# A change to a kernel

A Trainium2 kernel in raw Bass. Each change is traced through the code before it is run; then its result is given, and at the end why.

## The inputs

From the reference program:

~~~python
kernel_name = 'mk_hybrid_d2_jaxref_r8_8602c6'
~~~

The reference program's inputs, by name, type and shape:

~~~text
L0_attn_a_x: float32 [1, 2048, 128]
L0_attn_a_Wq: float32 [128, 512]
L0_attn_a_Wk: float32 [128, 512]
L0_attn_a_Wv: float32 [128, 128]
L0_attn_a_Wg: float32 [128, 128]
L0_attn_a_Wgk1: float32 [128, 16]
L0_attn_a_Wgk2: float32 [16, 512]
L0_attn_a_bgk2: float32 [512]
L0_attn_a_Wo: float32 [128, 128]
L0_attn_a_gnw: float32 [32]
L0_attn_b_Lambda: float32 [64]
L0_attn_b_log_dt: float32 [1]
L0_attn_b_B: float32 [64, 128]
L0_attn_b_C: float32 [128, 64]
L0_attn_b_D: float32 [128]
L0_ffn_w1_w: float32 [512, 128]
L0_ffn_w1_s: float32 [512]
L0_ffn_w2_w: float32 [512, 128]
L0_ffn_w2_s: float32 [512]
L0_ffn_h1_w: float32 [512, 512]
L0_ffn_h1_s: float32 [512]
L0_ffn_h2_w: float32 [512, 512]
L0_ffn_h2_s: float32 [512]
L0_ffn_w3_w: float32 [128, 512]
L0_ffn_w3_s: float32 [128]
L1_attn_a_W_dkv: float32 [128, 32]
L1_attn_a_W_uk: float32 [32, 512]
L1_attn_a_W_uv: float32 [32, 512]
L1_attn_a_W_dq: float32 [128, 64]
L1_attn_a_W_uq: float32 [64, 512]
L1_attn_a_W_qr: float32 [64, 256]
L1_attn_a_W_kr: float32 [128, 32]
L1_attn_a_W_out: float32 [512, 128]
L1_attn_a_idx_wq: float32 [128, 256]
L1_attn_a_idx_wk: float32 [128, 64]
L1_attn_a_idx_w: float32 [4]
L1_attn_a_raw_delta: float32 [16]
L1_attn_b_W_q: float32 [128, 128]
L1_attn_b_b_q: float32 [128]
L1_attn_b_W_k: float32 [128, 128]
L1_attn_b_b_k: float32 [128]
L1_attn_b_W_v: float32 [128, 128]
L1_attn_b_b_v: float32 [128]
L1_attn_b_W_o: float32 [128, 128]
L1_attn_b_b_o: float32 [128]
L1_ffn_w_gate: int32 [384, 128]
L1_ffn_w_up: int32 [384, 128]
L1_ffn_w_down: int32 [128, 384]
~~~

## The kernel

This version passes the check below. Parts that the changes do not touch are left out, as marked.

~~~python
from contextlib import ExitStack
import numpy as np
import concourse.bass as bass
from concourse import mybir
F32 = mybir.dt.float32
F32R = mybir.dt.float32r
I32 = mybir.dt.int32
U32 = mybir.dt.uint32
ALU = mybir.AluOpType
ACT = mybir.ActivationFunctionType
P = 128
T = 2048
C = 512
NCH = T // C
# ... lines 15 to 21 stand in the diff
NIH = 4
KTOP, LW = 96, 64
JG = KTOP - LW
ROW = 2 * DR + DC
SCALE = (DH + DR) ** -0.5
GQ = 16
NG = P // GQ
WIN = LW + GQ
QD = P // JG
# ... lines 31 to 92 left out
class Steps:
    def __init__(self, eng, sem):
        self.eng, self.sem, self.base, self.loop, self.k = eng, sem, 0, 0, 0
    def enter(self, i, per):
        self.loop, self.k = i * per, 0
    def leave(self, per, times):
        assert self.k == per, (self.k, per)
        self.base, self.loop, self.k = self.base + per * times, 0, 0
    def did(self, ins):
        self.k += 1
        ins.then_inc(self.sem, 1)
        self.eng.wait_ge(self.sem, self.base + self.loop + self.k)
def hybrid_kernel(nc, d, out):
    with ExitStack() as ctx:
        def sem(name):
            return ctx.enter_context(nc.semaphore(name))
# ... lines 109 to 113 left out
        bank = [bank2[i // 2][:, (i % 2) * C:(i % 2) * C + C] for i in range(8)]
# ... lines 115 to 126 left out
        eps_col, one_col = cols[:, 0:1], cols[:, 1:2]
# ... lines 128 to 132 left out
        Wkeys, Wdq, Wqr1, Wqr2 = (load(n) for n in ("Wkeys", "Wdq", "Wqr1", "Wqr2"))
# ... lines 134 to 136 left out
        ARENA_LO, ARENA_HI = 25664, 5760
# ... lines 138 to 141 left out
        at = [0]
        def part(*shape, parts=P):
            n = int(np.prod(shape))
            hi = at[0] >= ARENA_LO
            a0 = at[0] - hi * ARENA_LO
            assert a0 + n <= (ARENA_HI if hi else ARENA_LO), (at[0], n)
            v = arenas[hi][0:parts, a0:a0 + n]
            at[0] += n
            if len(shape) == 2:
                v = v.rearrange("p (a b) -> p a b", a=shape[0])
            return v
# ... lines 153 to 169 left out
        at[0] = ARENA_LO
        w1r, w2r, w3r = over("w1r", [HID], F32R), over("w2r", [HID], F32R), over("w3r", [NM, P], F32R)
        h1r, h2r = over("h1r", [NM, HID], F32R), over("h2r", [NM, HID], F32R)
        at[0] = LAYER
# ... lines 174 to 177 left out
        a_exp, a_dt, a_neg, a_dec, carry = (over("ssm_" + n, [8], parts=64)[:, 0:1] for n in
                                            ("exp_lam", "dt", "neg_log", "decay", "carry"))
        keep, states = over("ssm_keep", [C], parts=64), over("ssm_state_sb", [T], parts=64)
        at[0] = LAYER
        KL, ki = part(T, parts=ROW), part(T)
        qi = part(2, T)
        Muv = part(NH, P, parts=DC)
        TOPK = at[0]
# ... lines 186 to 199 stand in the diff
        top8 = part(JG)
        idx_f = part(JG)
        G = [part(P // 4, ROW) for _ in range(2)]
        QL_in, QG_in = part(NH, P, parts=ROW), part(NH, P, parts=ROW)
        QL, QG = part(NG, P, parts=ROW), part(NG, P, parts=ROW)
        Vloc = [part(NG, DC, parts=WIN) for _ in range(2)]
        GR = [part(4, ROW) for _ in range(2)]
        GT = [part(C, parts=ROW) for _ in range(2)]
# ... lines 208 to 210 left out
        PTl = [part(P, parts=WIN) for _ in range(2)]
        mx, nb, ssum, rsum = (part(2) for _ in range(4))
        OT = [part(NH, P, parts=DC) for _ in range(2)]
        at[0] = ARENA_LO
        decay_row = part(T)
        at[0] = LAYER
# ... lines 217 to 225 left out
        key_table = dram("key_table", (T, ROW))
        q_rot = {n: dram("q_" + n, (2, P, T)) for n in ("l", "g")}
        q_lat = dram("q_lat", (NH * DC, T))
        (s_tab, s_gla, s_ssm, s_ffn, s_tk, s_lin, s_int) = (
            sem("loaded_" + n) for n in ("tables", "gla", "ssm", "ffn", "topk", "lin", "int"))
        x_loaded, x_ready = sem("x_loaded"), sem("x_ready")
        ln_centered, ln_squared, ln_var, ln_sd, ln_diag, ln_inv, ln_applied = (
            sem("ln_" + n) for n in ("centered", "squared", "var", "sd", "diagonal", "inverse_spread", "applied"))
        dve_step, act_step, pool_step, pe_step = sem("dve_step"), sem("act_step"), sem("pool_step"), sem("pe_step")
        LOADS = {
            s_tab: ["ident", "center", "mean_col", "ones", "cols"],
            s_gla: ["gWv", "gWg", "gWo", "Wgk1", "Wgk2", "bgk2", "gnw", "mean_head", "gla_mask", "scan_keep"],
            s_ffn: ["w1", "w2", "h1", "h2", "w3", "w1s", "w2s", "h1s", "h2s", "w3s"],
            s_ssm: ["lam", "log_dt", "sBT", "sCT", "sD"],
            s_tk: ["Wkeys", "Wdq", "Wqr1", "Wqr2", "Wiq", "Wik", "iw", "rank_rope", "score_mask",
                   "score_mask_first", "index_mask", "index_mask_first"],
# ... lines 242 to 245 left out
        (g_nb, g_r, g_rs, g_z, g_rect, g_ln, g_G, g_xs, g_v, g_vts, g_proj, g_exp, g_qk, g_A, g_AT, g_kT, g_kTs,
         g_dS, g_S, g_Su, g_o, g_out, g_gp, g_gate, g_osq, g_oms, g_osd, g_on, g_y) = (
            sem("gla_" + n) for n in (
# ... lines 249 to 251 left out
                "read_out", "read_out_copied", "gate_projected", "gate_ready", "squared", "mean_sq", "rms",
                "normed", "projected_out"))
        (f_w, f_x_hi, f_x, f_up, f_silu, f_gated, f_gated_hi, f_a, f_hid, f_gelu, f_lo, f_down) = (
            sem("ffn_" + n) for n in (
                "weights_rounded", "x_hi", "x_split", "up", "silu", "gated", "gated_hi", "gated_split", "hidden",
# ... lines 257 to 268 stand in the diff
        q_loaded, a_q = sem("queries_loaded"), sem("queries_regrouped")
        v_loaded = [sem(f"local_values_loaded{b}") for b in range(2)]
        (a_rot, a_gt, a_gts, a_s, a_max, a_exp_s, a_pt, a_pts, a_pv, a_pn, a_otc, a_y, a_x) = (
            sem("attn_" + n) for n in (
# ... lines 273 to 275 left out
        (l_q, l_qr, l_qf, l_kv, l_lk, l_lv, l_KV, l_W, l_nd, l_num, l_rden, l_cols, l_rt, l_o, l_y, l_in) = (
            sem("lin_" + n) for n in (
                "q", "q_relu", "q_features", "kv", "k_features", "values", "keys_x_values", "weights_ready", "num_den",
                "num_copied", "den_inverse", "den_columns", "den_spread", "normed", "projected", "decay_loaded"))
        (n_w, n_x_hi, n_x, n_up, n_silu, n_gated, n_gated_hi, n_a, n_down) = (
            sem("int_" + n) for n in ("weights_ready", "x_hi", "x_split", "up", "silu", "gated", "gated_hi",
                                      "gated_split", "down"))
        stored = sem("stored")
        ATTN_LAG = NG
# ... lines 285 to 316 left out
        def regroups(s):
            i, at_ = divmod(s - ATTN_LAG, NG)
# ... lines 319 to 322 left out
        L_GLA, L_FFN0, L_SSM, L_FFN1, L_TOPK, L_INT0, L_LIN, L_INT1 = range(8)
        def chunk(a, c):
            return a[:, bass.ds(c * C, C)]
        block = ctx.enter_context(nc.Block())
        @block.sync
        def _(sp):
            sp.dma_start(x[:, :], d["xT"]).then_inc(x_loaded, 16)
            for s, names in LOADS.items():
                for n in names:
                    sp.dma_start(LOAD[n][:], d[n]).then_inc(s, 16)
                if s is s_gla:
                    sp.dma_start(gWq, d["gWq"]).then_inc(s, 16)
                    sp.dma_start(gWk, d["gWk"]).then_inc(s, 16)
            for n, dst in (("gate_i", gate_i), ("up_i", up_i), ("down_i", down_i)):
                sp.dma_start(dst[:], d[n]).then_inc(s_int, 16)
# ... lines 338 to 360 stand in the diff
                    sp.wait_ge(a_q, 4 * i)
                half = DR // 2
                for dst, n in ((QL_in, "l"), (QG_in, "g")):
                    for r in range(4):
                        src = q_rot[n][r % 2][:, i * P:(i + 1) * P].rearrange("(h f) t -> f h t", f=half)
                        sp.dma_start(dst[r * half:(r + 1) * half], src).then_inc(q_loaded, 16)
                    src = q_lat[:, i * P:(i + 1) * P].rearrange("(h c) t -> c h t", c=DC)
                    sp.dma_start(dst[2 * DR:ROW], src).then_inc(q_loaded, 16)
                if i >= 2:
                    sp.wait_ge(a_pv, NG * (i - 1))
                for g in range(NG):
                    s0 = max(i * P + g * GQ - LW, 0)
                    sp.dma_start(Vloc[b][:, g, :], key_table[s0:s0 + WIN, 2 * DR:ROW]).then_inc(v_loaded[b], 16)
            sp.wait_ge(x_ready, 4 * L_INT0 + 4)
            sp.dma_start(decay_row, d["decay_row"]).then_inc(l_in, 16)
            with sp.Fori(0, NCH) as c:
                sp.wait_ge(x_ready, 4 * L_INT1 + 5 + c)
                sp.dma_start(chunk(out, c), chunk(x, c)).then_inc(stored, 16)
# ... lines 379 to 392 stand in the diff
                if i >= 2:
                    pool.wait_ge(a_pv, NG * (i - 1))
                for q in range(P // 4):
                    pool.indirect_dma_start(
                        out=G[b][:, q, :], out_offset=None, in_=key_table,
                        in_offset=bass.IndirectOffsetOnAxis(ap=idx_T[:, i, q:q + 1], axis=0),
                    ).then_inc(gathered[b][q // 4], 16)
        @block.tensor
        def _(pe):
            def mm(out_, lhsT, rhs, start=True, stop=True, **kw):
                return pe.matmul(out_, lhsT, rhs, start=start, stop=stop, **kw)
            def ln_center(k, r):
                for u in range(2):
                    n = 4 * k + r * 2 + u
                    pe.wait_ge(x_ready, n + 1)
# ... lines 408 to 424 left out
            def gla():
                pe.wait_ge(s_gla, N_GLA + 32)
                with pe.Fori(0, NCH) as c:
                    pe.wait_ge(ln_applied, LN0 + 4 * L_GLA + 1 + c)
                    pe.wait_ge(g_rect, GH * c + 1)
                    mm(bank[0][0:16, :], Wgk1[:], chunk(xn, c)).then_inc(g_r, 1)
                    pe.wait_ge(g_rs, c + 1)
                    for h in range(GH):
                        pe.wait_ge(g_rect, GH * c + h + 1)
                        mm(bank[h], Wgk2[:, h * GDK:(h + 1) * GDK], r_sb).then_inc(g_z, 1)
                pe.wait_ge(g_rect, GH * NCH + GH)
# ... lines 436 to 486 left out
                with pe.Fori(0, 2) as r:
                    for u in range(2):
                        c = 2 * r + u
                        pe.wait_ge(g_gate, c + 1)
                        mm(bank[u], gWg[:], chunk(xn, c)).then_inc(g_gp, 1)
                with pe.Fori(0, 2) as r:
# ... lines 493 to 495 left out
                    for u in range(2):
                        pe.wait_ge(g_on, 2 * r + u + 1)
                        mm(bank[u], gWo[:], chunk(oT, 2 * r + u)).then_inc(g_y, 1)
            def ffn(layer, k):
                pe.wait_ge(f_w, 5)
                for r in range(2):
                    R = 2 * k + r
                    pe.wait_ge(x_ready, 4 * layer + 4 + 2 * r)
# ... lines 504 to 542 left out
            def ssm():
                pe.wait_ge(s_ssm, N_SSM)
                with pe.Fori(0, NCH) as c:
                    pe.wait_ge(ln_applied, LN0 + 4 * L_SSM + 1 + c)
                    pe.wait_ge(x_ready, 4 * L_SSM + 4 + c)
                    mm(bank[0][0:64, :], sBT[:], chunk(xn, c)).then_inc(ss_u, 1)
                    pe.wait_ge(ss_x, c + 1)
                    mm(bank[1], sCT[:], chunk(states, c)).then_inc(ss_y, 1)
            def topk_setup():
                pe.wait_ge(s_tk, N_TK)
                pe.wait_ge(t_w, 64)
                pe.wait_ge(x_ready, 4 * L_TOPK + 4)
                for h in range(NH):
                    last = mm(bank[0][0:DCQ, h * DC:(h + 1) * DC], WuqT[:, h, :], WukT[:, h, :])
                for h in range(NH):
                    last = mm(bank[1 + h // 4][0:DC, (h % 4) * P:(h % 4 + 1) * P], WuvT[:, h, :], Wout[:, h, :])
                last.then_inc(t_wm, 1)
# ... lines 560 to 574 stand in the diff
                    for j in range(4):
                        last = pe.transpose(bank[1][:, j * ROW:(j + 1) * ROW], raw[:, j * P:(j + 1) * P],
                                            ident[0:ROW, 0:ROW])
                    last.then_inc(t_rows, 1)
# ... lines 579 to 583 left out
            def index_scores(i, k):
# ... lines 585 to 589 left out
                mm(bank[6 + u % 2][:, 0:w], qi[lo_:lo_ + 64, h // 2, i * P:(i + 1) * P],
                   ki[lo_:lo_ + 64, s0:s0 + w]).then_inc(i_s, 1)
# ... lines 592 to 622 left out
            def values(n):
# ... lines 624 to 630 left out
                for j in range(4):
                    last = mm(o_[:, j * w:(j + 1) * w], G[b][:, g * 4 + j, 2 * DR:ROW], PTg[n % 2][:, j * w:(j + 1) * w],
                              False, True, skip_group_check=True)
                last.then_inc(a_pv, 1)
            def out_project(i):
                pe.wait_ge(a_otc, NG * (i + 1))
                bank5_free((a_x, i + 1))
                for h in range(NH):
                    last = mm(bank[5][:, 128:256], Muv[:, h, :], OT[i % 2][:, h, :], h == 0, h == NH - 1,
# ... lines 640 to 646 stand in the diff
                        rows_turn(n + 1)
                    if 0 <= n < GROUPS:
                        scores(n)
                    if 0 <= n - 2 < GROUPS:
# ... lines 651 to 662 left out
            def int_ffn(layer, k):
                pe.wait_ge(n_w, 3)
                for r in range(2):
                    R = 2 * k + r
                    ahead = (layer, 1) if r == 0 else (layer + 1, 0) if layer == L_INT0 else None
                    pe.wait_ge(x_ready, 4 * layer + 4 + 2 * r)
# ... lines 669 to 690 left out
            def linear_attention():
# ... lines 692 to 723 left out
                for r in range(2):
                    pe.wait_ge(x_ready, 4 * L_LIN + 4 + 2 * r)
# ... lines 726 to 764 left out
        def _(act):
            steps = Steps(act, act_step)
            fn = nc.scalar.activation
            def ln_square(k, r):
                for u in range(2):
                    act.wait_ge(ln_centered, 4 * k + r * 2 + u + 1)
                    fn(sq[:, u, :], bank[4 + u], ACT.Square).then_inc(ln_squared, 1)
                    fn(xn[:, (2 * r + u) * C:(2 * r + u + 1) * C], bank[4 + u], ACT.Copy)
            def ln_sqrt(k, r):
                for u in range(2):
                    act.wait_ge(ln_var, 4 * k + r * 2 + u + 1)
                    fn(sd_col[:, u, :], bank[6 + u][:, 0:C // P], ACT.Sqrt, bias=eps_col).then_inc(ln_sd, 1)
            def layer_norm(k, pairs=(0, 1)):
# ... lines 778 to 786 stand in the diff
                    act.wait_ge(g_r, c + 1)
                    fn(r_sb, bank[0][0:16, :], ACT.Copy).then_inc(g_rs, 1)
                    for h in range(GH):
                        act.wait_ge(g_z, GH * c + h + 1)
                        fn(chunk(G_all[:, h, :], c), bank[h], ACT.Abs, bias=bgk2[:, h:h + 1])
                        fn(chunk(relu_z[:, h, :], c), bank[h], ACT.Relu, scale=-1.0, bias=neg_bgk2[:, h:h + 1])\
                            .then_inc(g_rect, 1)
                    act.wait_ge(g_rect, GH * (c + 2))
                    g = G_all[:, :, bass.ds(c * C, C)]
                    steps.did(fn(g, g, ACT.Exp, scale=-1.0))
                steps.leave(NCH, 1)
                for c in range(NCH):
                    g = G_all[:, :, bass.ds(c * C, C)]
                    fn(g, g, ACT.Ln, bias=one_col).then_inc(g_ln, 1)
                def prepare(n, u, first=False):
# ... lines 802 to 806 left out
                    fn(emG, G_all[:, :, bass.ds(n * P, P)], ACT.Exp, scale=1.0 / 16).then_inc(g_exp, 1)
                def values_copy(n, u):
                    act.wait_ge(g_v, n + 1)
                    fn(vt[u], bank[2][:, 0:P], ACT.Copy).then_inc(g_vts, 1)
                def tile(i, u, first=False, last_tile=False):
# ... lines 812 to 816 left out
                    fn(kIT, bank[4].rearrange("p (h d) -> p h d", h=GH), ACT.Copy).then_inc(g_kTs, 1)
# ... lines 818 to 826 left out
                for c in range(NCH):
                    act.wait_ge(g_gp, c + 1)
                    fn(chunk(gate, c), bank[c % 2], ACT.Silu).then_inc(g_gate, 1)
                act.wait_ge(g_out, NT)
                with act.Fori(0, 2) as r:
                    for u in range(2):
                        fn(o_sq[:, u, :], chunk(oT, 2 * r + u), ACT.Square).then_inc(g_osq, 1)
                    for u in range(2):
                        act.wait_ge(g_oms, 2 * r + u + 1)
                        fn(o_sd[:, u, :], bank[2 + u], ACT.Sqrt, bias=eps_col).then_inc(g_osd, 1)
            def ffn(layer, k):
                act.wait_ge(x_ready, 4 * layer + 4)
                def x_round(r):
                    for u in range(2):
# ... lines 841 to 844 left out
                        fn(x_hi[:, u, :], xn[:, c * C:(c + 1) * C], ACT.Copy).then_inc(f_x_hi, 1)
                x_round(0)
                for r in range(2):
                    R = 2 * k + r
                    def gated_round(j):
# ... lines 850 to 852 left out
                        fn(a_hi[:, j, :], f_full[:, j % 4, :], ACT.Copy).then_inc(f_gated_hi, 1)
# ... lines 854 to 883 left out
            def ssm():
                act.wait_ge(s_ssm, N_SSM)
                act.wait_ge(x_ready, 4 * L_SSM + 4)
                fn(a_exp, lam[:], ACT.Exp)
                fn(a_dt, log_dt[:], ACT.Exp).then_inc(ss_a, 1)
                act.wait_ge(ss_a, 2)
                fn(a_dec, a_neg, ACT.Exp, scale=-1.0).then_inc(ss_a, 1)
            def topk_setup():
                act.wait_ge(t_wm, 1)
                fn(Mq, bank[0][0:DCQ, 0:NH * DC], ACT.Copy).then_inc(t_wc, 1)
                for a in range(2):
# ... lines 895 to 915 stand in the diff
                    fn(qt_sb[:, 1, :], bank[0], ACT.Copy).then_inc(t_qlats, 1)
                    act.wait_ge(t_store_k, STORES_K * (c + 1))
# ... lines 918 to 924 stand in the diff
                act.wait_ge(i_s, u + 1)
                if u >= 4:
                    act.wait_ge(i_used, u - 3)
                fn(relu[:, u % 4, 0:w], bank[6 + u % 2][:, 0:w], ACT.Relu).then_inc(i_relu, 1)
            def queries_regroup(i, pair):
# ... lines 930 to 933 left out
                for dst, src in ((QL, QL_in), (QG, QG_in)):
                    last = fn(dst[:, 2 * pair:2 * pair + 2, :].rearrange("r g (q h t) -> r (g q) h t", h=NH, t=QD),
                              src[:, :, 2 * GQ * pair:2 * GQ * (pair + 1)]
                              .rearrange("r h (q t) -> r q h t", t=QD), ACT.Copy)
                last.then_inc(a_q, 1)
            def rows_copy(n):
# ... lines 940 to 942 left out
                fn(GT[n % 2], bank[2 + n % 2][0:ROW, :], ACT.Copy).then_inc(a_gts, 1)
# ... lines 944 to 949 left out
            def probs_copy(n):
# ... lines 951 to 953 left out
                fn(PTl[n % 2], score_bank(n)[0:WIN, P:2 * P], ACT.Copy)
                fn(PTg[n % 2], score_bank(n)[:, 0:P], ACT.Copy).then_inc(a_pts, 1)
            def out_copy(n):
                i, g = n // NG, n % NG
                act.wait_ge(a_pv, n + 1)
                if n >= 2 * NG and g == 0:
                    act.wait_ge(a_y, i - 1)
                dst = OT[i % 2][:, :, g * GQ:(g + 1) * GQ].rearrange("c h (q t) -> c q h t", t=QD)
                fn(dst, score_bank(n)[0:DC, 2 * P:3 * P].rearrange("c (q h t) -> c q h t", h=NH, t=QD), ACT.Copy)\
# ... lines 963 to 968 stand in the diff
                    n = s - ATTN_LAG
                    if 0 <= n + 1 < GROUPS:
                        rows_copy(n + 1)
                    if 0 <= n - 2 < GROUPS:
# ... lines 973 to 982 left out
            def int_ffn(layer, k):
                act.wait_ge(x_ready, 4 * layer + 4)
                def x_round(r):
                    for u in range(2):
# ... lines 987 to 990 left out
                        fn(x_hi[:, u, :], xn[:, c * C:(c + 1) * C], ACT.Copy).then_inc(n_x_hi, 1)
                x_round(0)
                for r in range(2):
                    R = 2 * k + r
                    ahead = (layer, 1) if r == 0 else (layer + 1, 0) if layer == L_INT0 else None
                    def gated_round(j):
# ... lines 997 to 999 left out
                        fn(a_hi[:, j, :], f_full[:, j % 4, :], ACT.Copy).then_inc(n_gated_hi, 1)
                    for j in range(2 * NM2):
# ... lines 1002 to 1004 left out
                        fn(f_silu_sb[:, j % 2, :], bank[2 * (j % 2)], ACT.Silu, scale=INT_SCALE).then_inc(n_silu, 1)
# ... lines 1006 to 1014 left out
            def linear_attention():
                act.wait_ge(x_ready, 4 * L_LIN + 4)
                act.wait_ge(s_lin, N_LIN)
                ln_square(L_LIN, 1)
                for c in range(NCH):
# ... lines 1020 to 1022 left out
                    fn(lq[:, c % 2, :], bank[0], ACT.Relu, bias=lbq[:]).then_inc(l_qr, 1)
# ... lines 1024 to 1034 left out
                for r in range(2):
                    for u in range(2):
# ... lines 1037 to 1039 left out
                        fn(num[:, u, :], bank[u], ACT.Copy).then_inc(l_num, 1)
# ... lines 1041 to 1067 left out
        def _(dve):
# ... lines 1069 to 1091 left out
            def gla():
                dve.wait_ge(s_gla, N_GLA + 32)
                v.tensor_scalar(neg_bgk2, bgk2[:], -1.0, None, ALU.mult).then_inc(g_nb, 1)
# ... lines 1095 to 1105 left out
                def scale_qk(n, u):
# ... lines 1107 to 1109 left out
                    v.tensor_tensor(kI, heads(bank[1]), emG, ALU.mult).then_inc(g_qk, 1)
                def stage(n):
                    v.tensor_copy(xs_t, xn[:, bass.ds(n * P, P)]).then_inc(g_xs, 1)
                def read_out(n):
                    dve.wait_ge(g_o, n + 1)
                    v.tensor_copy(oT[:, bass.ds(n * P, P)], bank[3][:, 0:P]).then_inc(g_out, 1)
                def tile(i, u, first=False, last_tile=False):
# ... lines 1117 to 1122 left out
                    v.tensor_tensor(AT, heads(bank[5]), gla_mask[:].unsqueeze(1).to_broadcast([P, GH, P]),
                                    ALU.mult).then_inc(g_AT, 1)
# ... lines 1125 to 1151 left out
                with dve.Fori(0, 2) as r:
                    steps.enter(r, 4)
                    for u in range(2):
# ... lines 1155 to 1158 left out
                        dve.wait_ge(g_gate, c + 3)
                        v.scalar_tensor_tensor(chunk(oT, c), chunk(oT, c), gnw[:], chunk(gate, c), ALU.mult, ALU.mult)\
                            .then_inc(g_on, 1)
                    for u in range(2):
                        c = 2 * r + u
                        dve.wait_ge(g_y, c + 1)
                        v.tensor_tensor(chunk(x, c), chunk(x, c), bank[u], ALU.add).then_inc(x_ready, 1)
                steps.leave(4, 2)
            def ffn(layer, k):
# ... lines 1168 to 1175 left out
                for r in range(2):
# ... lines 1177 to 1181 left out
                    for j in range(2 * NM):
# ... lines 1183 to 1188 left out
                        v.scalar_tensor_tensor(f_full[:, j % 4, :], bank[2 * (j % 2) + 1], w2s[:, m:m + 1],
                                               f_silu_sb[:, j % 2, :], ALU.mult, ALU.mult).then_inc(f_gated, 1)
# ... lines 1191 to 1205 left out
                    for u in range(2):
                        c = 2 * r + u
                        dve.wait_ge(f_down, 2 * R + u + 1)
                        v.scalar_tensor_tensor(x[:, c * C:(c + 1) * C], bank[u], w3s[:], x[:, c * C:(c + 1) * C],
                                               ALU.mult, ALU.add).then_inc(x_ready, 1)
                steps.leave(steps.k, 1)
            def ssm():
                dve.wait_ge(s_ssm, N_SSM)
                dve.wait_ge(ss_a, 1)
                v.tensor_tensor(a_neg, a_exp, a_dt, ALU.mult).then_inc(ss_a, 1)
# ... lines 1216 to 1218 left out
                steps.did(v.memset(carry, 0.0))
                steps.leave(3, 1)
                with dve.Fori(0, NCH) as c:
                    steps.enter(c, 2)
                    dve.wait_ge(ss_u, c + 1)
                    v.tensor_tensor_scan(chunk(states, c), keep, bank[0][0:64, :], carry, ALU.mult, ALU.add)\
                        .then_inc(ss_x, 1)
                    dve.wait_ge(ss_x, c + 1)
                    steps.did(v.tensor_copy(carry, states[:, bass.ds(c * C + C - 1, 1)]))
                    dve.wait_ge(ln_applied, LN0 + 4 * L_SSM + 4)
                    steps.did(v.scalar_tensor_tensor(chunk(x, c), chunk(xn, c), sD[:], chunk(x, c),
                                                     ALU.mult, ALU.add))
                    dve.wait_ge(ss_y, c + 1)
# ... lines 1232 to 1266 stand in the diff
                best = top8[:, 8 * (k % N_ROUNDS):8 * (k % N_ROUNDS) + 8]
                if what == "sum":
                    s0, w, h = index_units(i)[k]
                    u = UNITS_BEFORE[i] + k
                    dve.wait_ge(i_relu, u + 1)
                    r_, s_ = relu[:, u % 4, 0:w], sc[:, s0:s0 + w]
                    if h == 0:
                        ins = v.tensor_scalar(s_, r_, iw[:, 0:1], None, ALU.mult)
                    else:
                        dve.wait_ge(i_used, u)
                        ins = v.scalar_tensor_tensor(s_, r_, iw[:, h:h + 1], s_, ALU.mult, ALU.add)
# ... lines 1278 to 1298 left out
            def rows_rotate(n):
# ... lines 1300 to 1303 left out
                v.tensor_tensor(GR[n % 2], G[i % 2][:, 4 * g:4 * g + 4, :],
                                rank_rope[:].unsqueeze(1).to_broadcast([P, 4, ROW]), ALU.mult).then_inc(a_rot, 1)
            def row_max(n):
# ... lines 1307 to 1315 left out
                v.tensor_scalar(nb[:, b:b + 1], mx[:, b:b + 1], -SCALE, None, ALU.mult).then_inc(a_max, 1)
            def probs_norm(n):
                b = n % 2
                dve.wait_ge(a_exp_s, n + 1)
                steps.did(v.reciprocal(rsum[:, b:b + 1], ssum[:, b:b + 1]))
                v.tensor_scalar(Pr[b], Pr[b], rsum[:, b:b + 1], None, ALU.mult).then_inc(a_pn, 1)
            def add_tile(i):
                dve.wait_ge(a_y, i + 1)
                xt = x[:, i * P:(i + 1) * P]
                v.tensor_tensor(xt, xt, bank[5][:, 128:256], ALU.add).then_inc(a_x, 1)
                if i % 4 == 3:
                    dve.wait_ge(a_x, i + 1)
                    v.engine_nop().then_inc(x_ready, 1)
# ... lines 1329 to 1334 stand in the diff
                    if 0 <= n + 2 < GROUPS:
                        rows_rotate(n + 2)
                    if 0 <= n - 1 < GROUPS:
                        probs_norm(n - 1)
# ... lines 1339 to 1348 left out
            def int_ffn(layer, k):
# ... lines 1350 to 1356 left out
                for r in range(2):
# ... lines 1358 to 1363 left out
                    for j in range(2 * NM2):
# ... lines 1365 to 1367 left out
                        v.scalar_tensor_tensor(f_full[:, j % 4, :], bank[2 * (j % 2) + 1], INT_SCALE,
                                               f_silu_sb[:, j % 2, :], ALU.mult, ALU.mult).then_inc(n_gated, 1)
# ... lines 1370 to 1374 left out
                    for u in range(2):
                        c = 2 * r + u
                        dve.wait_ge(n_down, 2 * R + u + 1)
                        v.scalar_tensor_tensor(x[:, c * C:(c + 1) * C], bank[u], INT_SCALE, x[:, c * C:(c + 1) * C],
                                               ALU.mult, ALU.add).then_inc(x_ready, 1)
# ... lines 1380 to 1384 left out
            def linear_attention():
# ... lines 1386 to 1389 left out
                for c in range(NCH):
                    dve.wait_ge(l_qr, c + 1)
                    v.tensor_tensor(qf[:, c * C:(c + 1) * C], lq[:, c % 2, :], decay_row[:, c * C:(c + 1) * C],
                                    ALU.mult).then_inc(l_qf, 1)
# ... lines 1394 to 1403 left out
                dve.wait_ge(l_KV, NCH)
                steps.did(v.tensor_copy(k_sum, bank[3][:, P:P + 1]))
                v.tensor_scalar(head_sums, head_cols[:], k_sum, None, ALU.mult)
                v.tensor_tensor(KVm, bank[3][:, 0:P], same_head[:], ALU.mult).then_inc(l_W, 1)
                for r in range(2):
# ... lines 1409 to 1416 left out
                    for u in range(2):
# ... lines 1418 to 1421 left out
                        v.tensor_tensor(lo[:, u, :], num[:, u, :], bank[2 + u], ALU.mult).then_inc(l_o, 1)
                    if r == 1:
                        ln_apply(L_INT1, 0)
                    for u in range(2):
                        c = 2 * r + u
                        dve.wait_ge(l_y, 2 * r + u + 1)
                        v.scalar_tensor_tensor(x[:, c * C:(c + 1) * C], bank[u], lbo[:], x[:, c * C:(c + 1) * C],
# ... lines 1429 to 1436 stand in the diff
            layer_norm(L_GLA)
            gla()
            layer_norm(L_FFN0, pairs=(0,))
            ffn(L_FFN0, 0)
# ... lines 1441 to 1444 left out
            layer_norm(L_TOPK, pairs=(1,))
# ... lines 1446 to 1501 left out
~~~

## The check

Each version is built for the chip and then run in the instruction-level simulator with its race detector on. The run must end, and the outputs must be finite and agree with the reference within bounds. A version can fail by a data race, a semaphore race, a deadlock, NaN or inf, wrong values, a read of memory that it has not written, or a refusal by the build. The simulator fills memory that was never written with NaN and refuses most reads of bytes that still belong to an earlier tile.

## Change 1, to the kernel above

~~~diff
--- before.py
+++ after.py
@@ -15,7 +15,7 @@
 NT = T // P
 EPS_LN = 1e-5
 LN0 = 2
-STORES_K, STORES_Q = 16, 96
+STORES_K, STORES_L, STORES_Q = 16, 32, 64
 EPS_LIN = 1e-6
 GH, GDK, GDV, GCHUNK = 4, 128, 32, 64
 NH, DR, DC, DCQ, DH = 8, 32, 32, 64, 64
@@ -186,14 +186,13 @@
         WuqT, WukT = part(NH, DCQ, parts=DH), part(NH, DC, parts=DH)
         WuvT, Wout = part(NH, DC, parts=DH), part(NH, P, parts=DH)
         Mq = part(NH * DC, parts=DCQ)
-        key_rope = part(C, parts=2 * DR)
-        rope_tab = part(4, C)
-        cq, raw, rows = part(C, parts=DCQ), part(C, parts=ROW), part(4, ROW)
+        rope_tab = part(4, T)
+        cq, raw = part(C, parts=DCQ), part(C, parts=ROW)
         k_abs = part(C, parts=2 * DR)
         q_abs, mu = part(2, C), part(2, C)
-        rot = part(4, C)
-        rot_t = part(2, C)
-        qt_sb = part(2, C)
+        rot_t, rot_tg = part(2, C), part(2, C)
+        at[0] = ARENA_LO
+        rot, qt_sb, key_rope, rows = part(4, C), part(2, C), part(T, parts=2 * DR), part(4, ROW)
         at[0] = TOPK
         I_s = part(2, T)
         relu = part(4, C)
@@ -257,12 +256,12 @@
                 "gelu", "gelu_split", "down"))
         ss_a, ss_u, ss_x, ss_y = (sem("ssm_" + n) for n in ("decay_ready", "inputs", "states", "outputs"))
         (t_w, t_wm, t_wc, t_wdone, t_cq, t_cqs, t_raw, t_kln, t_rawd, t_kl, t_rows, t_rowss, t_iq, t_iqs, t_qp,
-         t_qln, t_rot, t_qlat, t_qlats, t_tab) = (
+         t_qln, t_mu, t_rot, t_rotg, t_qlat, t_qlats, t_tab) = (
             sem("topk_" + n) for n in (
                 "weights", "merged", "merged_copied", "setup_done", "cq", "cq_copied", "raw_keys", "key_log",
                 "keys_ready", "local_keys", "key_rows", "key_rows_copied", "index_proj", "index_copied",
-                "query_proj", "query_log", "rotated", "q_latent", "q_latent_copied", "rope_tables"))
-        t_store_k, t_store_q = sem("topk_keys_stored"), sem("topk_queries_stored")
+                "query_proj", "query_log", "queries_positive", "rotated_window", "rotated_picked", "q_latent", "q_latent_copied", "rope_tables"))
+        t_store_k, t_store_l, t_store_q = (sem("topk_" + n + "_stored") for n in ("keys", "latents", "queries"))
         (i_s, i_relu, i_used, i_done, i_perm, i_idx) = (
             sem("index_" + n) for n in ("scores", "relu", "relu_used", "picked", "permuted", "ready"))
         gathered = [[sem(f"gathered{b}_{g}") for g in range(NG)] for b in range(2)]
@@ -338,23 +337,24 @@
             sp.wait_ge(x_ready, 4 * L_TOPK + 4)
             for n, dst in (("WuqT", WuqT), ("WukT", WukT), ("WuvT", WuvT), ("Wout", Wout)):
                 sp.dma_start(dst, d[n]).then_inc(t_w, 16)
+            for c in range(NCH):
+                for k, n in enumerate(("cos_ql", "sin_ql", "cos_qg", "sin_qg")):
+                    sp.dma_start(rope_tab[:, k, c * C:(c + 1) * C], d[n][:, c * C:(c + 1) * C]).then_inc(t_tab, 16)
+                sp.dma_start(key_rope[:, c * C:(c + 1) * C], d["key_rope"][:, c * C:(c + 1) * C]).then_inc(t_tab, 16)
             with sp.Fori(0, NCH) as c:
-                sp.wait_ge(t_rot, c + 1)
-                for k, n in enumerate(("cos_ql", "sin_ql", "cos_qg", "sin_qg")):
-                    sp.dma_start(rope_tab[:, k, :], chunk(d[n], c)).then_inc(t_tab, 16)
-                sp.dma_start(key_rope, chunk(d["key_rope"], c)).then_inc(t_tab, 16)
-                sp.wait_ge(t_rowss, c + 1)
+                sp.wait_ge(t_rowss, c + 2)
                 sp.dma_start(key_table[bass.ds(c * C, C), :].rearrange("(b p) r -> p b r", p=P), rows)\
                     .then_inc(t_store_k, 16)
                 sp.wait_ge(t_qlats, 2 * c + 2)
                 for k in range(2):
-                    sp.dma_start(chunk(q_lat[k * P:k * P + P, :], c), qt_sb[:, k, :]).then_inc(t_store_q, 16)
+                    sp.dma_start(chunk(q_lat[k * P:k * P + P, :], c), qt_sb[:, k, :]).then_inc(t_store_l, 16)
                 sp.wait_ge(t_rot, c + 2)
+                sp.wait_ge(t_rotg, c + 2)
                 for k, n in enumerate("llgg"):
                     sp.dma_start(chunk(q_rot[n][k % 2], c), rot[:, k, :]).then_inc(t_store_q, 16)
             sp.wait_ge(t_store_q, STORES_Q * (NCH + 1))
+            sp.wait_ge(t_store_l, STORES_L * (NCH + 1))
             sp.wait_ge(t_store_k, STORES_K * (NCH + 1))
-            sp.wait_ge(t_rot, NCH + 1)
             for i in range(NT):
                 b = i % 2
                 if i >= 1:
@@ -379,14 +379,30 @@
             sp.wait_ge(stored, 16 * NCH)
         @block.gpsimd
         def _(pool):
+            steps = Steps(pool, pool_step)
             pool.wait_ge(s_ffn, N_FFN)
             for dst, src in ((w1r, w1), (w2r, w2), (h1r, h1), (h2r, h2), (w3r, w3)):
                 pool.tensor_copy(dst[:], src[:]).then_inc(f_w, 1)
             pool.wait_ge(s_int, 48)
             for dst, src in ((gate_w, gate_i), (up_w, up_i), (down_w, down_i)):
                 pool.tensor_copy(dst[:], src[:]).then_inc(n_w, 1)
+            pool.wait_ge(x_ready, 4 * L_TOPK + 4)
+            for c in range(NCH):
+                pool.wait_ge(t_mu, c + 2)
+                pool.wait_ge(t_tab, 80 * (c + 1))
+                pool.wait_ge(t_store_q, STORES_Q * (c + 1))
+                cos, sin = rope_tab[:, 2, c * C:(c + 1) * C], rope_tab[:, 3, c * C:(c + 1) * C]
+                for b, (f0, f1, op) in enumerate(((cos, sin, ALU.subtract), (sin, cos, ALU.add))):
+                    steps.did(pool.tensor_tensor(rot_tg[:, 0, :], mu[:, 0, :], f0, ALU.mult))
+                    steps.did(pool.tensor_tensor(rot_tg[:, 1, :], mu[:, 1, :], f1, ALU.mult))
+                    last = pool.tensor_tensor(rot[:, 2 + b, :], rot_tg[:, 0, :], rot_tg[:, 1, :], op)
+                    if b == 0:
+                        steps.did(last)
+                last.then_inc(t_rotg, 1)
+                pool.wait_ge(t_rotg, c + 2)
             pool.wait_ge(t_store_k, STORES_K * (NCH + 1))
             pool.wait_ge(t_rot, NCH + 1)
+            pool.wait_ge(t_rowss, NCH + 1)
             for i in range(NT):
                 b = i % 2
                 pool.wait_ge(i_idx, i + 1)
@@ -560,15 +576,16 @@
                 pe.wait_ge(t_wc, 3)
                 pe.wait_ge(ln_applied, LN0 + 4 * L_TOPK + 4)
                 with pe.Fori(0, NCH) as c:
-                    pe.wait_ge(t_rot, c + 1)
+                    pe.wait_ge(t_mu, c + 1)
+                    pe.wait_ge(t_rowss, c + 1)
                     mm(bank[0][0:DCQ, :], Wdq[:], chunk(xn, c)).then_inc(t_cq, 1)
                     mm(bank[1][0:ROW, :], Wkeys[:], chunk(xn, c)).then_inc(t_raw, 1)
+                    pe.wait_ge(t_cqs, c + 1)
+                    mm(bank[5], Wqr1[:], cq)
+                    mm(bank[6], Wqr2[:], cq).then_inc(t_qp, 1)
                     mm(bank[2], Wiq[:, 0:P], chunk(xn, c))
                     mm(bank[3], Wiq[:, P:2 * P], chunk(xn, c))
                     mm(bank[4], Wik[:], chunk(xn, c)).then_inc(t_iq, 1)
-                    pe.wait_ge(t_cqs, c + 1)
-                    mm(bank[5], Wqr1[:], cq)
-                    mm(bank[6], Wqr2[:], cq).then_inc(t_qp, 1)
                     mm(bank[7], Mq[:, 0:P], cq).then_inc(t_qlat, 1)
                     mm(bank[0], Mq[:, P:2 * P], cq).then_inc(t_qlat, 1)
                     pe.wait_ge(t_rawd, c + 1)
@@ -640,7 +657,10 @@
                               skip_group_check=True)
                 last.then_inc(a_y, 1)
             def topk():
+                pe.wait_ge(t_mu, NCH + 1)
                 pe.wait_ge(t_rot, NCH + 1)
+                pe.wait_ge(t_rotg, NCH + 1)
+                pe.wait_ge(t_rowss, NCH + 1)
                 for s in range(SLOTS):
                     n = s - ATTN_LAG
                     if 0 <= n + 1 < GROUPS:
@@ -778,9 +798,6 @@
                 for r in pairs:
                     ln_square(k, r)
                     ln_sqrt(k, r)
-            def softplus_neg_abs(dst, done, parts=P):
-                steps.did(fn(dst, dst, ACT.Exp, scale=-1.0))
-                fn(dst, dst, ACT.Ln, bias=one_col[0:parts]).then_inc(done, 1)
             def gla():
                 act.wait_ge(g_nb, 1)
                 for c in range(NCH):
@@ -895,21 +912,23 @@
                     fn(Muv[:, 4 * a:4 * a + 4, :], bank[1 + a][0:DC, :].rearrange("c (h d) -> c h d", h=4),
                        ACT.Copy).then_inc(t_wc, 1)
                 with act.Fori(0, NCH) as c:
-                    steps.enter(c, 4)
+                    steps.enter(c, 2)
                     act.wait_ge(t_cq, c + 1)
                     fn(cq, bank[0][0:DCQ, :], ACT.Copy).then_inc(t_cqs, 1)
                     act.wait_ge(t_raw, c + 1)
-                    steps.did(fn(k_abs, bank[1][0:2 * DR, :], ACT.Abs))
-                    softplus_neg_abs(k_abs, t_kln, 2 * DR)
+                    fn(k_abs, bank[1][0:2 * DR, :], ACT.Abs)
+                    act.wait_ge(t_qp, c + 1)
+                    fn(q_abs[:, 0, :], bank[5], ACT.Abs)
+                    steps.did(fn(q_abs[:, 1, :], bank[6], ACT.Abs))
+                    fn(k_abs, k_abs, ACT.Exp, scale=-1.0)
+                    steps.did(fn(q_abs, q_abs, ACT.Exp, scale=-1.0))
+                    fn(k_abs, k_abs, ACT.Ln, bias=one_col[0:2 * DR]).then_inc(t_kln, 1)
+                    fn(q_abs, q_abs, ACT.Ln, bias=one_col).then_inc(t_qln, 1)
                     act.wait_ge(t_iq, c + 1)
                     fn(chunk(qi[:, 0, :], c), bank[2], ACT.Copy)
                     fn(chunk(qi[:, 1, :], c), bank[3], ACT.Copy)
                     fn(chunk(ki, c), bank[4], ACT.Copy).then_inc(t_iqs, 1)
-                    act.wait_ge(t_qp, c + 1)
-                    fn(q_abs[:, 0, :], bank[5], ACT.Abs)
-                    steps.did(fn(q_abs[:, 1, :], bank[6], ACT.Abs))
-                    softplus_neg_abs(q_abs, t_qln)
-                    act.wait_ge(t_store_q, STORES_Q * (c + 1))
+                    act.wait_ge(t_store_l, STORES_L * (c + 1))
                     act.wait_ge(t_qlat, 2 * c + 1)
                     fn(qt_sb[:, 0, :], bank[7], ACT.Copy).then_inc(t_qlats, 1)
                     act.wait_ge(t_qlat, 2 * c + 2)
@@ -918,7 +937,7 @@
                     act.wait_ge(t_rows, c + 1)
                     fn(rows, bank[1][:, 0:4 * ROW].rearrange("p (b r) -> p b r", b=4), ACT.Copy)\
                         .then_inc(t_rowss, 1)
-                steps.leave(4, NCH)
+                steps.leave(2, NCH)
             def index_relu(i, k):
                 s0, w, h = index_units(i)[k]
                 u = UNITS_BEFORE[i] + k
@@ -963,6 +982,8 @@
                     .then_inc(a_otc, 1)
             def topk():
                 act.wait_ge(t_rot, NCH + 1)
+                act.wait_ge(t_rotg, NCH + 1)
+                act.wait_ge(t_store_l, STORES_L * (NCH + 1))
                 act.wait_ge(t_store_q, STORES_Q * (NCH + 1))
                 act.wait_ge(t_store_k, STORES_K * (NCH + 1))
                 for s in range(SLOTS):
@@ -1232,35 +1253,32 @@
                     v.tensor_tensor(chunk(x, c), chunk(x, c), bank[1], ALU.add).then_inc(x_ready, 1)
                 steps.leave(2, NCH)
             def topk_setup():
-                with dve.Fori(0, NCH) as c:
-                    steps.enter(c, 13)
+                for c in range(NCH):
+                    at_ = slice(c * C, (c + 1) * C)
                     dve.wait_ge(t_kln, c + 1)
                     v.scalar_tensor_tensor(raw[0:2 * DR, :], bank[1][0:2 * DR, :], 0.0, k_abs, ALU.max, ALU.add)
                     v.tensor_copy(raw[2 * DR:ROW, :], bank[1][2 * DR:ROW, :]).then_inc(t_rawd, 1)
+                    dve.wait_ge(t_qln, c + 1)
+                    dve.wait_ge(t_rotg, c + 1)
+                    v.scalar_tensor_tensor(mu[:, 0, :], bank[5], 0.0, q_abs[:, 0, :], ALU.max, ALU.add)
+                    v.scalar_tensor_tensor(mu[:, 1, :], bank[6], 0.0, q_abs[:, 1, :], ALU.max, ALU.add)\
+                        .then_inc(t_mu, 1)
+                    dve.wait_ge(t_mu, c + 2)
                     dve.wait_ge(t_rawd, c + 1)
                     dve.wait_ge(t_tab, 80 * (c + 1))
-                    v.tensor_tensor(chunk(KL[0:2 * DR, :], c), raw[0:2 * DR, :], key_rope, ALU.mult)
-                    v.tensor_copy(chunk(KL[2 * DR:ROW, :], c), raw[2 * DR:ROW, :])
-                    dve.wait_ge(t_qln, c + 1)
-                    steps.did(v.scalar_tensor_tensor(mu[:, 0, :], bank[5], 0.0, q_abs[:, 0, :], ALU.max, ALU.add))
-                    steps.did(v.scalar_tensor_tensor(mu[:, 1, :], bank[6], 0.0, q_abs[:, 1, :], ALU.max, ALU.add))
+                    v.tensor_tensor(KL[0:2 * DR, at_], raw[0:2 * DR, :], key_rope[:, at_], ALU.mult)
+                    v.tensor_copy(KL[2 * DR:ROW, at_], raw[2 * DR:ROW, :])
                     dve.wait_ge(t_store_q, STORES_Q * (c + 1))
-                    for k in range(2):
-                        cos, sin = rope_tab[:, 2 * k, :], rope_tab[:, 2 * k + 1, :]
-                        for b, (f0, f1, op) in enumerate(((cos, sin, ALU.subtract), (sin, cos, ALU.add))):
-                            steps.did(v.tensor_tensor(rot_t[:, 0, :], mu[:, 0, :], f0, ALU.mult))
-                            steps.did(v.tensor_tensor(rot_t[:, 1, :], mu[:, 1, :], f1, ALU.mult))
-                            if k == 1 and b == 1:
-                                dve.wait_ge(t_iqs, c + 1)
-                                dve.wait_ge(t_qlats, 2 * c + 2)
-                                dve.wait_ge(t_rowss, c + 1)
-                            last = v.tensor_tensor(rot[:, 2 * k + b, :], rot_t[:, 0, :], rot_t[:, 1, :], op)
-                            if k == 1 and b == 1:
-                                last.then_inc(t_rot, 1)
-                                dve.wait_ge(t_rot, c + 2)
-                            else:
-                                steps.did(last)
-                steps.leave(13, NCH)
+                    cos, sin = rope_tab[:, 0, at_], rope_tab[:, 1, at_]
+                    for b, (f0, f1, op) in enumerate(((cos, sin, ALU.subtract), (sin, cos, ALU.add))):
+                        steps.did(v.tensor_tensor(rot_t[:, 0, :], mu[:, 0, :], f0, ALU.mult))
+                        steps.did(v.tensor_tensor(rot_t[:, 1, :], mu[:, 1, :], f1, ALU.mult))
+                        last = v.tensor_tensor(rot[:, b, :], rot_t[:, 0, :], rot_t[:, 1, :], op)
+                        if b == 0:
+                            steps.did(last)
+                    last.then_inc(t_rot, 1)
+                    dve.wait_ge(t_rot, c + 2)
+                steps.leave(steps.k, 1)
             def pick(i, what, k):
                 W = index_width(i)
                 sc = I_s[:, i % 2, 0:W]
@@ -1329,6 +1347,9 @@
             def topk():
                 dve.wait_ge(s_tk, N_TK)
                 dve.wait_ge(t_store_q, STORES_Q * (NCH + 1))
+                dve.wait_ge(t_store_l, STORES_L * (NCH + 1))
+                dve.wait_ge(t_rowss, NCH + 1)
+                dve.wait_ge(t_rotg, NCH + 1)
                 dve.wait_ge(t_store_k, STORES_K * (NCH + 1))
                 for s in range(SLOTS):
                     n = s - ATTN_LAG
@@ -1429,8 +1450,8 @@
                                                ALU.add, ALU.add).then_inc(x_ready, 1)
                 steps.leave(steps.k, 1)
             v.engine_nop().then_inc(ln_applied, LN0)
-            for s, free in ((g_rect, GH), (g_gate, 2), (t_rot, 1), (t_store_k, STORES_K), (t_store_q, STORES_Q),
-                            ):
+            for s, free in ((g_rect, GH), (g_gate, 2), (t_mu, 1), (t_rot, 1), (t_rotg, 1), (t_rowss, 1),
+                            (t_store_k, STORES_K), (t_store_l, STORES_L), (t_store_q, STORES_Q)):
                 v.engine_nop().then_inc(s, free)
             dve.wait_ge(x_loaded, 16)
             v.engine_nop().then_inc(x_ready, 4)
~~~

### Trace

1. The hunks in order.
- Constants: `STORES_Q` 96 becomes `STORES_L` 32 plus `STORES_Q` 64.
- Arena: `rope_tab` grows to `part(4, T)`, `rot_tg` is new, and `rot`, `qt_sb`, `key_rope` (now T wide) and `rows` move to the high arena.
- Semaphores: `t_mu`, `t_rotg`, `t_store_l` are added.
- SP: all table loads are issued before the chunk loop; the store waits change; the final `t_rot` wait goes.
- Pool: rotates the picked queries into `rot[:, 2:4]`, and gains a `t_rowss` wait.
- PE setup: waits `t_mu`, `t_rowss`; the banks 5/6 matmuls move ahead of banks 2 to 4.
- PE topk: more waits.
- ACT: `softplus_neg_abs` goes, key and query softplus are interleaved, steps per trip go from 4 to 2, and topk gains waits.
- DVE: a Python loop, `mu` under `t_mu`, local rotation only, more topk waits, and new credits.

2. Does the space fit? Setup after TOPK: WuqT 512, WukT 256, WuvT 256, Wout 1024, Mq 256, rope_tab 8192, cq 512, raw 512, k_abs 512, q_abs+mu 2048, rot_t+rot_tg 2048. The sum is 16128 words. TOPK is LAYER + 2048 + 2048 + 4096 + 1024 = LAYER + 9216, so the end is LAYER + 25344 against 25664. LAYER's value is left out. The attention parts reach past 25664, and the assert forbids straddling, so one must end there exactly. I_s 4096, relu 2048, top8+idx_f 64, G 6144, QL_in+QG_in 2048 and QL+QG 2048 make 16448, and 9216 + 16448 = 25664, which fits LAYER = 0. LAYER = 1024 would put QG in the high arena, where QG 1024, Vloc 512, GR 768, GT 1024, PTl 256, the small columns 8 and OT 2048 already make 5640, before `Pr` and `PTg`. So LAYER = 0 is very likely, with 320 words left. High side: 2048 + 1024 + 2048 + 384 = 5504 against 5760. It fits.

3. Pool operands: `mu`, `rope_tab`, `rot_tg` and `rot` are all SBUF float32, so the rule that GpSimd cannot touch PSUM is kept. `steps.did` waits after each product; the last add is followed by `pool.wait_ge(t_rotg, c + 2)`. Five `did` calls per trip with loop 0 and k cumulative give targets 1 to 20, matching the increments. Closed.

4. `mu` handshake. DVE at c=0 waits `t_rotg` 1 (credit), writes mu, and `t_mu` becomes 2; Pool waits `t_mu` 2. At c=1 DVE waits `t_rotg` 2, which is Pool's trip 0. DVE's own reads ended with `t_rot`. At c=3 it waits 4 and Pool ends at 5 = NCH+1. Ordered.

5. PSUM reuse on PE. At c=1 `pe.wait_ge(t_mu, 2)` proves that DVE's reads of banks 1, 5 and 6 ended; `pe.wait_ge(t_rowss, 2)` proves that ACT's strict FIFO passed its copies of banks 0 to 4, 7 and 1 from trip 0. At c=3 both need 4. Within a trip bank 0 is refilled by the second latent matmul after `t_cqs`. Closed.

6. ACT: k_abs and q_abs `Abs`, then `did`; both `Exp`, then `did`; both `Ln`. The second of each pair increments, and ACT is strict FIFO, so the first is covered. Two `did` per trip matches `leave(2, NCH)`. q_abs is rewritten at c=1 after `t_qp` 2, which PE issues after `t_mu` 2, thus after DVE read it. k_abs goes the same way through `t_raw`. Closed.

7. Stores. At c=0 `t_store_l` holds credit 32; two latent DMAs bring 64, which is what ACT waits for at c=1. `t_store_q` 64 plus four DMAs of 16 gives 128 = 64·2. The next trip's stores are gated by `t_qlats` or by `t_rot` and `t_rotg`, which need that wait first, so no later store can stand in. `rows`: ACT waits `STORES_K * (c + 1)`, and SP waits `t_rowss` c+2. The totals 320, 160 and 80 are all reached.

8. Could the waits cycle? SP at trip c needs rowss c+2, then qlats, then rot and rotg. ACT reaches rowss using stores of trip c−1 only; DVE and Pool likewise. No cycle.

9. Handing over to attention. Does G over rope_tab, cq or raw race? Pool waits `t_rot`, `t_rowss` of NCH+1 and ran its own reads. SP's writes follow the full `t_store_q`, after waits on `t_rot` and `t_rotg` in the loop. qi and ki: PE waits `t_rowss` NCH+1, after `t_iqs` in ACT order. DVE and ACT wait for the stores and `t_rotg`. Closed.

10. Table loads. Formerly `sp.wait_ge(t_rot, c + 1)` stood before each chunk's five loads. Now the Python loop issues twenty DMAs, each `.then_inc(t_tab, 16)`, with nothing between them. They write disjoint columns, so no overwriting occurs. The readers are `dve.wait_ge(t_tab, 80 * (c + 1))` and `pool.wait_ge(t_tab, 80 * (c + 1))`: 80, 160, 240, 320. Is 80 met only by chunk 0's five loads?

11. Total possible is 320, and all twenty loads may be in flight together. The Trainium skill's DMA page says that completion is not FIFO per issuing engine, each SDMA engine posting its own +1, and that with DMAs sharing a semaphore a wait for an intermediate total can pass on a later DMA's early increments while an earlier one has not fully landed. One schedule: four loads of chunk 0 land fully (64), the `key_rope` load has 10 engines done (74), and chunk 1's cos_ql load has 6 engines done (80). The wait at 80 passes while part of `key_rope[:, 0:512]` is missing. The same holds at 160; only 320 is a full total.

12. Does anything else order it? At the wait for 80, `t_kln`, `t_mu`, `t_qln` and `t_rot` come from compute and say nothing of the loads. The long compute before DVE's first reading may let all loads land, but that is timing. The other printed groups wait for the full sum (`t_w` 64, `s_int` 48) or use separate semaphores (`gathered[b][q // 4]`). `t_tab` alone among the printed semaphores has partial waits over ungated loads.

13. Weighing: space, rotation, banks and stores close. The fault is the `t_tab` partial wait that increments of different DMAs can meet. The unordered reads of `rope_tab` and `key_rope` are its consequence, so a data race is the second candidate. The forecast is a semaphore race on `t_tab`; a pass remains possible if the detector treats one queue's loads as landing in order.

Verdict before the run: it fails with a semaphore race (chance of passing: 17 in 100).

### Result

The version failed with a semaphore race.

~~~text
SemaphoreRace: Pool (I-546) waits for semaphore $186 topk_rope_tables >= 80, which can be met by SP (I-135) (incremented it to 16), SP (I-136) (incremented it to 32), SP (I-137) (incremented it to 48), SP (I-138) (incremented it to 64), SP (I-139) (incremented it to 80) and also by SP (I-150) (incremented it to 256), SP (I-151) (incremented it to 272), SP (I-152) (incremented it to 288), SP (I-153) (incremented it to 304), SP (I-154) (incremented it to 320): on hardware the wait may pass after either.
~~~

## Trying a fix

Steps 10 to 12 found this fault. Pool's I-546 waits for 80 on `t_tab`; SP's I-135 to I-139 are chunk 0's loads, I-150 to I-154 chunk 3's. Only 320 proves all twenty landed, so Pool and DVE must wait for `80 * NCH`, without extra semaphores.

~~~diff
--- before.py
+++ after.py
@@ -390,5 +390,5 @@
             for c in range(NCH):
                 pool.wait_ge(t_mu, c + 2)
-                pool.wait_ge(t_tab, 80 * (c + 1))
+                pool.wait_ge(t_tab, 80 * NCH)
                 pool.wait_ge(t_store_q, STORES_Q * (c + 1))
                 cos, sin = rope_tab[:, 2, c * C:(c + 1) * C], rope_tab[:, 3, c * C:(c + 1) * C]
@@ -1266,5 +1266,5 @@
                     dve.wait_ge(t_mu, c + 2)
                     dve.wait_ge(t_rawd, c + 1)
-                    dve.wait_ge(t_tab, 80 * (c + 1))
+                    dve.wait_ge(t_tab, 80 * NCH)
                     v.tensor_tensor(KL[0:2 * DR, at_], raw[0:2 * DR, :], key_rope[:, at_], ALU.mult)
                     v.tensor_copy(KL[2 * DR:ROW, at_], raw[2 * DR:ROW, :])
~~~

Twenty increments of 16 make exactly 320, so no load is left uncounted on either engine. SP issues all twenty before its chunk loop without awaiting DVE or Pool, so the larger target cannot deadlock. No space or semaphore is added. The remaining risk is a hidden race in the new store waits or the handover to attention; those closed in the trace, so a pass is likely. Chance of passing: 88 in 100.

The patched version passed the check.

The run confirms that a wait for the full 320 on both engines closes the race; it was not run on a chip. The patch cures the fault but adds more order than needed: chunk 0's rotation now waits for chunk 3's loads, so that overlap is given up, while the hoisted loads stay. "Pool and DVE must wait for `80 * NCH`" is too strong: one semaphore per chunk, awaited at 80, would also give full totals. SP does await DVE before the loads, through `sp.wait_ge(x_ready, 4 * L_TOPK + 4)`, but neither engine's `t_tab` wait comes before that count, so no cycle follows. DVE's line was not tested alone.

## Why change 1 failed

The deciding rule comes from the Trainium skill's DMA page: completion is not FIFO per issuing engine, and loads in flight that share a semaphore can fill each other's count. Before the change, `sp.wait_ge(t_rot, c + 1)` stood before each chunk's loads, and DVE raised `t_rot` only after its own `t_tab` wait, so one group was in flight. By that page a chip could also read `rope_tab` or `key_rope` before the data lands; not run on a chip.

The trace in hindsight. Step 11 decided it, after step 10 saw the removed wait. Its schedule, 64 + 10 + 6 = 80, mixes chunk 0 with chunk 1, while the message pairs chunk 0 with the fourth chunk; the fault is the same. Step 2 rested on the left-out value of `LAYER`; its sums recount to 16128, 25344 and 5504, and the failing version was itself built and reached the race detector, so the asserts in `part` held and the doubt whether the space fits is settled. The store counts of step 7 and the `mu` handshake of step 4 are kept by the patched version, which passed. Step 12 put the other printed groups too simply: `q_loaded` and `v_loaded[b]` each serve several tiles, with SP's waits on `a_q` and `a_pv` between them, and the waits of their readers are left out.

To carry over. When DMA loads are hoisted out of a loop whose wait held them apart, check every partial-count wait on their shared semaphore. Unless a wait asks for the full total of all loads that can be in flight, the later loads need their own semaphore, or must be ordered after the wait or after the increments that it counts.
